# A change to a kernel

A Trainium2 kernel in raw Bass. Each change is traced through the code before it is run; then its result is given, and at the end why.

## The inputs

From the reference program:

~~~python
kernel_name = 'mk_early_fusion_d1_tok_img1024_r4_4831ce'
~~~

The reference program's inputs, by name, type and shape:

~~~text
x: float32 [16, 3, 96, 96]
txt: float32 [16, 32, 256]
L0_tok_cls_token: float32 [1, 1, 256]
L0_tok_cls_pos_embedding: float32 [1, 1, 256]
L0_tok_ln1_g: float32 [768]
L0_tok_ln1_b: float32 [768]
L0_tok_W: float32 [768, 256]
L0_tok_bias: float32 [256]
L0_tok_ln2_g: float32 [256]
L0_tok_ln2_b: float32 [256]
L0_attn_wq: float32 [256, 256]
L0_attn_wk: float32 [256, 256]
L0_attn_wv: float32 [256, 256]
L0_ffn_shared_up: float32 [1, 256, 1024]
L0_ffn_shared_down: float32 [1, 1024, 256]
L0_ffn_routed_up: float32 [8, 256, 1024]
L0_ffn_routed_down: float32 [8, 1024, 256]
L0_ffn_router_w: float32 [256, 8]
~~~

## The kernel

This version passes the check below. Parts that the changes do not touch are left out, as marked.

~~~python
from contextlib import ExitStack
import concourse.bass as bass
from concourse import mybir
F32 = mybir.dt.float32
F32R = mybir.dt.float32r
I32 = mybir.dt.int32
U32 = mybir.dt.uint32
ALU = mybir.AluOpType
ACT = mybir.ActivationFunctionType
AX = mybir.AxisListType
P = 128
NB, NPATCH, NTXT, D, F, NE = 16, 36, 32, 256, 1024, 8
SEQ = 1 + NPATCH + NTXT
T = NB * SEQ
PATCH = 768
EPS = 1e-5
KD = D // P
KF = F // P
TOK = 96
NTOK = NB * NPATCH // TOK
KP = PATCH // P
GB = 4
NG = NB // GB
GT = GB * SEQ
QSCALE = 1.0 / 16.0
NT = -(-T // P)
TPAD = NT * P
ROWS = [min(P, T - P * i) for i in range(NT)]
NBUF_FLAT = 3
LAG = 3
SG = 3
NSG = NT // SG
SN = SG * P
TILES = (2 * T - NE) // P + NE
XW = D + 5
C_TOK, C_EXP, C_GATE = D, D + 1, D + 3
CAP = -(-T // P)
RING = 3
EW = 2 * KD * F
UPW = KD * F
NX = NE + 1
S_VALID, S_RANK, S_THR, S_TILE = 0, NT, NT + NE, NT + NE + CAP
S_TOK = S_TILE + TILES
S_ONE = S_TOK + NT + 1
NSMALL = S_ONE + NE
def fusion_layer(nc, patches, txt, cls_token, cls_pos, ln1_gb, tok_w, tok_bias, ln2_g, ln2_b,
# ... lines 47 to 50 left out
    def sb(name, shape, dt=F32, where=ctx, side="left"):
        return where.enter_context(nc.sbuf_tensor(name, shape, dt, side=side))
    def sem(name):
        return ctx.enter_context(nc.semaphore(name))
    img_d = nc.dram_tensor("img_tokens", [NB * NPATCH, D], F32).ap()
    h2_d = nc.dram_tensor("h_after_attention", [T, D], F32).ap()
    slots_d = nc.dram_tensor("slots", [TILES * P, XW], F32).ap()
    with ctx:
# ... lines 59 to 91 left out
        ring0 = early.enter_context(nc.sbuf_tensor("ring0", [P, 2 * EW], F32))
# ... lines 93 to 103 left out
        vecs = sb("vecs", [TOK, 3, D], where=early)
# ... lines 105 to 107 left out
        clsr = sb("clsr", [1, 3, D], where=early)
        wqk2 = sb("wqk2", [P, 2, 2, KD, D], F32R, where=early)
        wv2 = sb("wv2", [P, 2, KD, D], F32R, where=early)
        rope = sb("rope", [P, 2, SEQ], where=early)
# ... lines 112 to 118 left out
        qks = sb("qks", [P, 2, 2, GT], where=early)
        qsin = sb("qsin", [P, 2, 2, GT], where=early)
# ... lines 121 to 137 left out
        ps = ctx.enter_context(nc.psum_tensor("ps", [P, 8, 512], F32))
        patches_in = [sem(f"patches_in{i}") for i in range(NTOK)]
        tok_w_in, tok_vec_in, consts_in = sem("tok_w_in"), sem("tok_vec_in"), sem("consts_in")
        attn_w_in, cls_in, router_in = sem("attn_w_in"), sem("cls_in"), sem("router_in")
# ... lines 142 to 147 left out
        cls_ready, first_in = sem("cls_ready"), sem("first_in")
        pe_in, rope_in, text_in = sem("pe_in"), sem("rope_in"), sem("text_in")
# ... lines 150 to 153 left out
        a_qks, a_sin = sem("a_qks"), sem("a_sin")
# ... lines 155 to 167 left out
        slots_init, slots_out = sem("slots_init"), sem("slots_out")
# ... lines 169 to 178 left out
        needs = [-(-(P * i + ROWS[i]) // GT) for i in range(NT)]
        def flat_tiles_after(g):
            return [i for i in range(NT) if needs[i] == g]
        flat_bank = [2 + i % 2 if needs[i] < NG - 1 else 4 + 2 * (i % 2) for i in range(NT)]
        hidden_bank, turned_bank = 2, 0
        up_bank, down_bank = (2, 3), (0, 1, 5)
        block = ctx.enter_context(nc.Block())
        def run_steps(eng, step):
            for s in range(-1, 3):
                step(s, s % 2, first=True, x=s >= 0, tr=s >= 0)
            pairs = (TILES - 2 - 3) // 2
            with eng.Fori(0, pairs) as i:
                for c in range(2):
                    step(2 * i + (3 + c), (3 + c) % 2)
            for s in range(3 + 2 * pairs, TILES + 1):
                step(s, s % 2, x=s + 2 < TILES, up=s + 1 < TILES, tr=s < TILES)
        @block.sync
        def _(sp):
            for i in range(NTOK):
                sp.dma_start(xp[:, i, :], patches[TOK * i:TOK * (i + 1), :]).then_inc(patches_in[i], 16)
            for n, v in enumerate((tok_bias, ln2_g, ln2_b)):
                sp.dma_start(vecs[:, n, :], v.partition_broadcast(TOK)).then_inc(tok_vec_in, 16)
            sp.dma_start(clsr[:, 0, :], cls_token).then_inc(cls_in, 16)
            sp.dma_start(clsr[:, 1, :], cls_pos).then_inc(cls_in, 16)
            sp.dma_start(pe[:, :, :], c_pe).then_inc(pe_in, 16)
            sp.dma_start(h[1 + NPATCH:SEQ, :, :], txt.rearrange("b s d -> s b d")).then_inc(text_in, 16)
            for n, w in enumerate((wq, wk)):
                sp.dma_start(wqk[:, n, :, :], w.rearrange("(k p) d -> p k d", p=P)).then_inc(attn_w_in, 16)
            sp.dma_start(wvs[:, :, :], wv.rearrange("(k p) d -> p k d", p=P)).then_inc(attn_w_in, 16)
            sp.dma_start(rope[:, :, :], c_rope).then_inc(rope_in, 16)
            sp.dma_start(small[:, :], c_small).then_inc(consts_in, 16)
            sp.dma_start(rw[:, :, :], router_w.rearrange("(k p) e -> p k e", p=P)).then_inc(router_in, 16)
            sp.wait_ge(cls_ready, 1)
            sp.dma_start(h[0:1, :, :], clsr[0:1, 2:3, :].to_broadcast([1, NB, D])).then_inc(text_in, 16)
            g = 0
            for i in range(NTOK):
                sp.wait_ge(t_done, i + 1)
                sp.dma_start(img_d[TOK * i:TOK * (i + 1), :], tt[:, i % 3, :]).then_inc(img_out[i], 16)
                while g < NG and NPATCH * GB * (g + 1) <= TOK * (i + 1):
                    for j in range(i + 1):
                        sp.wait_ge(img_out[j], 16)
                    sp.dma_start(h[1:1 + NPATCH, GB * g:GB * (g + 1), :],
                                 img_d[NPATCH * GB * g:NPATCH * GB * (g + 1), :].rearrange("(b s) d -> s b d", s=NPATCH)
                                 ).then_inc(h_in[g], 16)
                    g += 1
            sp.wait_ge(empty_row, 1)
            sp.dma_start(slots_d.rearrange("(t p) w -> p t w", p=P),
                         gact[:, 0:1, 0:XW].to_broadcast([P, TILES, XW])).then_inc(slots_init, 16)
            sp.dma_start(out[T:T + P, :], gact[:, 0, 0:D]).then_inc(slots_init, 16)
            for g in range(NG):
                sp.wait_ge(a_h2, g + 1)
                sp.dma_start(h2_d[GT * g:GT * (g + 1), :].rearrange("(b s) d -> s b d", s=SEQ),
                             h[:, GB * g:GB * (g + 1), :]).then_inc(h2_out[g], 16)
                sp.wait_ge(h2_out[g], 16)
                for i in flat_tiles_after(g + 1):
                    if i >= NBUF_FLAT:
                        sp.wait_ge(f_base, i - NBUF_FLAT + 1)
                        sp.wait_ge(f_normed, i - NBUF_FLAT + 1)
                    n = i % NBUF_FLAT
                    sp.dma_start(h2f[0:ROWS[i], n, :], h2_d[P * i:P * i + ROWS[i], :]).then_inc(f_in[n], 16)
            for q in range(NSG - 1):
                sp.wait_ge(s_base, SG * (q + 1))
                sp.dma_start(out[SN * q:SN * (q + 1), :].rearrange("(i p) d -> p i d", p=P),
                             base[:, SG * q:SG * (q + 1), :]).then_inc(base_out, 16)
            sp.wait_ge(slots_out, 16 * 2 * NT)
            for t in range(2):
                sp.dma_start(xg[:, t, :], slots_d[P * t:P * (t + 1), :]).then_inc(x_in[t], 16)
            with sp.Fori(0, (TILES - 3) // 2) as i:
                for c in range(2):
                    sp.wait_ge(x_tr, 2 * i + (1 + c))
                    sp.wait_ge(x_meta, 2 * i + (1 + c))
                    sp.dma_start(xg[:, c, :], slots_d[bass.ds(2 * P * i + P * (2 + c), P), :]).then_inc(x_in[c], 16)
            t = TILES - 1
            sp.wait_ge(x_tr, t - 1)
            sp.wait_ge(x_meta, t - 1)
            sp.dma_start(xg[:, t % 2, :], slots_d[P * t:P * (t + 1), :]).then_inc(x_in[t % 2], 16)
            sp.wait_ge(y_out, 16 * TILES)
        @block.gpsimd
        def _(pool):
            link_count = [0]
            def link(ins):
                link_count[0] += 1
                ins.then_inc(s_pool, 1)
                pool.wait_ge(s_pool, link_count[0])
            def load_weights(n):
                if n < 2 * NX:
                    if n >= 2:
                        pool.wait_ge(w_free, n - 1)
                    pool.dma_start(stage[:, n % 2, :], (w_up, w_dn)[n % 2][n // 2, :, :]).then_inc(w_in[n % 2], 16)
            def tiles_before(x):
                return pool.value_load(tend_int[0:1, x - 1:x], min_val=0, max_val=TILES)
            def split(x, part, c0, c1):
                pool.wait_ge(w_in[part], 16 * (x + 1))
                hi, lo = (ring[:, x % RING, v, UPW * part + c0:UPW * part + c1] for v in range(2))
                link(nc.gpsimd.tensor_scalar(hi, stage[:, part, c0:c1], 1.0, 0.0, ALU.mult, ALU.add))
                return nc.gpsimd.tensor_tensor(lo, stage[:, part, c0:c1], hi.bitcast(F32), ALU.subtract)
            def turn_done(x):
                pool.wait_ge(w_free, 2 * x + 2)
                pool.sem_inc(w_ready, 4)
            def prepare_half(x, part):
                if x > RING and part == 0:
                    pool.wait_ge(ffn_done, tiles_before(x - RING) + 1)
                    pool.sem_inc(slot_free, 1)
                elif x == RING and part == 0:
                    pool.wait_ge(ffn_done, 1)
                split(x, part, 0, UPW).then_inc(w_free, 1)
                if part == 1:
                    turn_done(x)
                load_weights(2 * x + part + 2)
            link(nc.gpsimd.memset(half_neg[:, :], -0.5))
            pool.sem_inc(half_ready, 1)
            nc.gpsimd.memset(hT_n[:, :, :, T:TPAD].bitcast(F32), 0.0).then_inc(pads, 1)
            def root(o, i, n, done):
                nc.gpsimd.tensor_tensor(o, i, half_neg[0:n, 0:o.shape[-1]], ALU.pow).then_inc(done, 1)
            def attention_root(g):
                pool.wait_ge(a_stats, g + 1)
                root(ars[:, g, :], amv[:, g, :, 1], SEQ, a_rstd)
            for k in range(NTOK + 4):
                if k < NTOK:
                    pool.wait_ge(t_stats, k + 1)
                    root(trs[:, k:k + 1], tmv[:, k, 1:2], TOK, t_rstd)
                if k == NTOK + 3:
                    attention_root(1)
                i = k - 4
                if 0 <= i < NTOK:
                    pool.wait_ge(t_norm2, i + 1)
                    o = tt[:, i % 3, :]
                    link(nc.gpsimd.tensor_tensor(o, o, vecs[:, 1, :], ALU.mult))
                    nc.gpsimd.tensor_tensor(o, o, pe[:, i, :], ALU.add).then_inc(t_done, 1)
                if k == NTOK + 1:
                    attention_root(0)
                i = k - 3
                if 0 <= i < NTOK:
                    pool.wait_ge(t_stats2, i + 1)
                    root(trs[:, NTOK + i:NTOK + i + 1], tmv[:, NTOK + i, 1:2], TOK, t_rstd2)
                if k == 3:
                    pool.wait_ge(tok_vec_in, 48)
                    pool.wait_ge(pe_in, 16)
                    link(nc.gpsimd.tensor_tensor(pe[:, :, :], pe[:, :, :],
                                                 vecs[:, 2:3, :].to_broadcast([TOK, NTOK, D]), ALU.add))
                    pool.wait_ge(cls_in, 32)
                    nc.gpsimd.tensor_tensor(clsr[:, 2, :], clsr[:, 0, :], clsr[:, 1, :], ALU.add).then_inc(cls_ready, 1)
                if k in (1, 2):
                    load_weights(k - 1)
            def attention_sin(g):
                if g == 0:
                    pool.wait_ge(rope_in, 16)
                if g >= 1:
                    pool.wait_ge(a_rope, g)
                for n in (1, 0):
                    pool.wait_ge(a_qks, 2 * g + 2 - n)
                    last = nc.gpsimd.tensor_tensor(
                        qsin[:, n, :, :].rearrange("p w (b s) -> p (w b) s", b=GB),
                        qks[:, n, :, :].rearrange("p w (b s) -> p (w b) s", b=GB),
                        rope[:, 1:2, :].to_broadcast([P, 2 * GB, SEQ]), ALU.mult)
                    last.then_inc(a_sin, 1)
            def flat_roots(g):
                for i in flat_tiles_after(g):
                    pool.wait_ge(f_stats, i + 1)
                    root(rs2[0:ROWS[i], i:i + 1], mv2[0:ROWS[i], i, 1:2], ROWS[i], f_rstd)
            def flat_bases(g):
                for i in flat_tiles_after(g):
                    pool.wait_ge(f_normed, i + 1)
                    r = ROWS[i]
                    nc.gpsimd.tensor_tensor(base[0:r, i, :], h2f[0:r, i % NBUF_FLAT, :], hx[0:r, i, 0:D],
                                            ALU.add).then_inc(f_base, 1)
            def shared_piece(n):
                part = n // 2
                last = split(0, part, UPW // 2 * (n % 2), UPW // 2 * (n % 2 + 1))
                if n % 2:
                    last.then_inc(w_free, 1)
                    if n == 3:
                        turn_done(0)
                    load_weights(part + 2)
            attention_root(2)
            attention_sin(0)
            pool.wait_ge(a_w, 1)
            pool.wait_ge(t_mm, NTOK)
            shared_piece(0)
            attention_root(3)
            for g in range(NG):
                if g + 1 < NG:
                    attention_sin(g + 1)
                if g < 3:
                    shared_piece(g + 1)
                flat_roots(g)
                flat_bases(g)
            pool.wait_ge(a_h2, NG)
            for g in range(NG):
                pool.wait_ge(h2_out[g], 16)
            split(1, 0, 0, UPW // 2)
            flat_roots(NG)
            split(1, 0, UPW // 2, UPW).then_inc(w_free, 1)
            load_weights(4)
            flat_bases(NG)
            prepare_half(1, 1)
            pool.wait_ge(slots_init, 32)
            pool.wait_ge(r_slots, 1)
            for i in range(NT):
# ... lines 378 to 386 left out
            for t in range(TILES):
# ... lines 388 to 391 left out
                pool.indirect_dma_start(out, bass.IndirectOffsetOnAxis(ap=dest[:, t:t + 1].bitcast(U32), axis=0),
                                        y_all[:, t, :], None, compute_op=ALU.add).then_inc(y_out, 16)
        @block.scalar
        def _(act):
# ... lines 396 to 410 left out
            def attention_norm(g):
                act.wait_ge(a_rstd, g + 1)
                act.wait_ge(a_norm_in, g + 1)
                if g >= 1:
                    act.wait_ge(a_tr, g)
                for b in range(GB):
                    last = nc.scalar.activation(hn[:, b, :], h[:, GB * g + b, :], ACT.Identity,
                                                bias=anb[:, g, b:b + 1], scale=ars[:, g, b:b + 1])
                last.then_inc(a_normed, 1)
            def attention_copy(g):
                act.wait_ge(a_tr, g + 1)
                if g >= 2:
                    act.wait_ge(a_v, g - 1)
                nc.scalar.activation(hT[:, g % 2, 0, :, :], ps[:, 0:2, 0:GT], ACT.Copy).then_inc(a_hT, 1)
            def attention_halves(g):
                act.wait_ge(a_qk, g + 1)
                if g >= 1:
                    act.wait_ge(a_sin, 2 * g)
                    act.wait_ge(a_rope, g)
                for n in (1, 0):
                    nc.scalar.activation(qks[:, n, :, :], ps[:, 2 + 2 * n:4 + 2 * n, 0:GT], ACT.Copy).then_inc(a_qks, 1)
            def attention_values(g):
                act.wait_ge(a_v, g + 1)
                if g >= 2:
                    act.wait_ge(a_pv, g - 1)
                nc.scalar.activation(vv[:, g % 2, :, :].rearrange("p (a b) d -> p a (b d)", a=2),
                                     ps[0:SEQ, 6:8, :], ACT.Copy).then_inc(a_vs, 1)
            def attention_exp(g):
                act.wait_ge(a_sub, g + 1)
                if g >= 1:
                    act.wait_ge(a_pT, g)
                nc.scalar.activation(pr[:, :, :], sc[:, :, :], ACT.Exp, scale=QSCALE).then_inc(a_exp, 1)
            def flat_high(tiles):
                for i in tiles:
                    act.wait_ge(f_tr, i + 1)
                    nc.scalar.activation(hT_n[:, 0, :, P * i:P * i + ROWS[i]],
                                         ps[:, flat_bank[i], 0:KD * P].rearrange("p (k t) -> p k t", k=KD)[:, :, 0:ROWS[i]],
                                         ACT.Copy).then_inc(f_hi, 1)
            attention_norm(0)
            attention_copy(0)
            attention_norm(1)
            attention_halves(0)
            attention_values(0)
            attention_copy(1)
            attention_norm(2)
            for g in range(NG):
                attention_exp(g)
                if g == NG - 1:
                    flat_high(flat_tiles_after(g - 1))
                if g + 1 < NG:
                    attention_halves(g + 1)
                if g + 2 < NG:
                    attention_copy(g + 2)
                if g + 1 < NG:
                    flat_high(flat_tiles_after(g - 1))
                    attention_values(g + 1)
                if g + 3 < NG:
                    attention_norm(g + 3)
            def shared_act(n0, n1):
                for n in range(n0, n1):
                    act.wait_ge(s_up, n + 1)
                    if n >= 2:
                        act.wait_ge(s_lo, n - 1)
                    nc.scalar.activation(gact[:, n % 2, :], ps[:, up_bank[n % 2], 0:SN], ACT.Gelu).then_inc(s_act, 1)
            act.wait_ge(slots_init, 32)
            def logits_copy(q):
                act.wait_ge(l_turned, q + 1)
                nc.scalar.activation(lturn[:, SN * q:SN * (q + 1)], ps[0:NE, 7, 0:SN], ACT.Copy).then_inc(l_taken, 1)
            shared_act(0, 5)
            flat_high(flat_tiles_after(NG - 1))
            logits_copy(0)
            shared_act(5, 6)
            flat_high(flat_tiles_after(NG)[:-1])
            logits_copy(1)
            flat_high(flat_tiles_after(NG)[-1:])
            shared_act(6, KF)
            logits_copy(2)
# ... lines 488 to 490 left out
            def x_high(s, c, first=False):
                act.wait_ge(x_tr, s + 3)
                if not (first and s < 0):
                    act.wait_ge(e_up, 2 * s + 2)
                nc.scalar.activation(xgT[:, c, 0, :, :], ps[:, 4, 0:KD * P].rearrange("p (k t) -> p k t", k=KD),
                                     ACT.Copy).then_inc(x_hi, 1)
# ... lines 497 to 523 left out
        def _(te):
            def transpose(o, i, n):
                return nc.tensor.transpose(o, i, ident[0:n, 0:n])
            def ring_place(turn):
                return nc.s_assert_within(turn % 4, 0, RING - 1,
                                          skip_runtime_bounds_check_because="eplace is made of a place in the ring")
            te.wait_ge(first_in, 32)
            def tok_transposes(i):
                te.wait_ge(t_normed, i + 1)
                if i >= 2:
                    te.wait_ge(t_aff, i - 1)
                for c in range(KP):
                    last = transpose(ps[:, 2 * (i % 2) + c // 3, TOK * (c % 3):TOK * (c % 3 + 1)],
                                     xp[:, i, P * c:P * (c + 1)], TOK)
                last.then_inc(t_tr, 1)
            def tok_product(i):
                te.wait_ge(t_aff, i + 1)
                if i >= 2:
                    te.wait_ge(t_stats2, i - 1)
                for c in range(KP):
                    last = nc.tensor.matmul(ps[0:TOK, 4 + i % 2, 0:D], xT[:, i % 2, c, :], tw[:, c, :],
                                            start=c == 0, stop=c == KP - 1)
                last.then_inc(t_mm, 1)
# ... lines 547 to 552 left out
            def attention_transposes(g):
                te.wait_ge(a_normed, g + 1)
                if g >= 1:
                    te.wait_ge(a_low, g)
                if g >= 3:
                    te.wait_ge(a_h2, g - 2)
                for b in range(GB):
                    for c in range(KD):
                        last = transpose(ps[:, c, SEQ * b:SEQ * (b + 1)], hn[:, b, P * c:P * (c + 1)], SEQ)
                last.then_inc(a_tr, 1)
            def attention_qk(g):
# ... lines 564 to 574 left out
                last.then_inc(a_qk, 1)
            def attention_v(g):
                if g >= 1:
                    te.wait_ge(a_sub, g)
                    te.wait_ge(a_pTs, g)
                for b in (2, 3, 0, 1):
                    last = split_product(ps[0:SEQ, 6 + b // 2, D * (b % 2):D * (b % 2 + 1)],
                                         [([hT[:, g % 2, v, c, SEQ * b:SEQ * (b + 1)] for v in range(2)],
                                           [wv2[:, v, c, :] for v in range(2)]) for c in range(KD)])
                last.then_inc(a_v, 1)
            def attention_scores(g):
                te.wait_ge(a_rope, g + 1)
                te.wait_ge(a_vs, g + 1)
                for b in range(GB):
                    for c in range(KD):
                        last = nc.tensor.matmul(ps[0:SEQ, 7, SEQ * b:SEQ * (b + 1)], qk[:, c, 0, SEQ * b:SEQ * (b + 1)],
                                                qk[:, c, 1, SEQ * b:SEQ * (b + 1)], start=c == 0, stop=c == KD - 1)
                last.then_inc(a_scores, 1)
            def attention_probs(g):
                te.wait_ge(a_exp, g + 1)
                for b in range(GB):
                    last = transpose(ps[0:SEQ, 6, SEQ * b:SEQ * (b + 1)], pr[:, b, :], SEQ)
                last.then_inc(a_pT, 1)
            def attention_out(g):
                te.wait_ge(a_pTs, g + 1)
                te.wait_ge(a_low, min(g + 3, NG))
                for b in range(GB):
                    last = nc.tensor.matmul(ps[0:SEQ, b // 2, D * (b % 2):D * (b % 2 + 1)], prT[:, b, :],
                                            vv[:, g % 2, b, :], start=True, stop=True)
                last.then_inc(a_pv, 1)
            def flat_transposes(tiles):
                for i in tiles:
                    te.wait_ge(f_normed, i + 1)
                    if flat_bank[i] >= 2:
                        te.wait_ge(a_qks, 2 * NG)
                    if flat_bank[i] == 6:
                        te.wait_ge(a_pTs, NG)
                    if i >= 2:
                        te.wait_ge(f_lo, i - 1)
                    for c in range(KD):
                        last = transpose(ps[:, flat_bank[i], P * c:P * c + ROWS[i]],
                                         hx[0:ROWS[i], i, P * c:P * (c + 1)], ROWS[i])
                    last.then_inc(f_tr, 1)
            def x_transposes(s, c, first=False):
                te.wait_ge(x_in[c], 8 * s + (32 - 8 * c))
                if not (first and s < -1):
                    te.wait_ge(x_lo, s + 2)
                for k in range(KD):
                    last = transpose(ps[:, 4, P * k:P * (k + 1)], xg[:, c, P * k:P * (k + 1)], P)
                last.then_inc(x_tr, 1)
            def x_transposes(s, c, first=False):
                te.wait_ge(x_in[c], 8 * s + (32 - 8 * c))
                if not (first and s < -1):
                    te.wait_ge(x_lo, s + 2)
                for k in range(KD):
                    last = transpose(ps[:, 4, P * k:P * (k + 1)], xg[:, c, P * k:P * (k + 1)], P)
                last.then_inc(x_tr, 1)
            def split_product(o, pairs):
                for n, (a, b) in enumerate(pairs):
                    nc.tensor.matmul(o, a[0], b[0], start=n == 0, stop=False)
                    nc.tensor.matmul(o, a[0], b[1], start=False, stop=False)
                    last = nc.tensor.matmul(o, a[1], b[0], start=False, stop=n == len(pairs) - 1)
                return last
            def router(q):
                te.wait_ge(a_sub, NG)
                te.wait_ge(rws_ready, 1)
                te.wait_ge(f_lo, SG * (q + 1))
                if q >= 1:
                    te.wait_ge(l_taken, q)
                split_product(ps[0:NE, 7, 0:SN],
                              [([rws[:, v, c, :] for v in range(2)],
                                [hT_n[:, v, c, SN * q:SN * (q + 1)] for v in range(2)])
                               for c in range(KD)]).then_inc(l_turned, 1)
            def router_turn():
                te.wait_ge(l_taken, NSG)
                for i in range(NT):
                    last = transpose(ps[:, 7, SN + NE * i:SN + NE * (i + 1)], lturn[:, P * i:P * (i + 1)], NE)
                last.then_inc(logits, 1)
            def shared_up(n0, n1):
                for n in range(n0, n1):
                    q, f = n // KF, n % KF
                    te.wait_ge(f_lo, SG * (q + 1))
                    if n >= 2:
                        te.wait_ge(s_act, n - 1)
                    split_product(ps[:, up_bank[n % 2], 0:SN],
                                  [([ring[:, 0, v, F * c + P * f:F * c + P * (f + 1)] for v in range(2)],
                                    [hT_n[:, v, c, SN * q:SN * (q + 1)] for v in range(2)]) for c in range(KD)]
                                  ).then_inc(s_up, 1)
# ... lines 663 to 677 left out
            def shared_steps(n0, n1):
                for n in range(n0, n1):
                    shared_up(n, n + 1)
                    shared_down(n - LAG, n - LAG + 1)
            attention_transposes(0)
            attention_qk(0)
            attention_v(0)
            attention_transposes(1)
            attention_scores(0)
            for g in range(NG - 1):
                attention_qk(g + 1)
                attention_probs(g)
                if g + 2 < NG:
                    attention_transposes(g + 2)
                flat_transposes(flat_tiles_after(g - 1))
                attention_v(g + 1)
                attention_out(g)
                attention_scores(g + 1)
            flat_transposes(flat_tiles_after(NG - 2))
            attention_probs(NG - 1)
            te.wait_ge(w_ready, 4)
            te.wait_ge(f_lo, len([i for i in range(NT) if needs[i] < NG - 1]))
            shared_up(0, 1)
            attention_out(NG - 1)
            shared_up(1, 3)
            te.wait_ge(pads, 1)
            shared_steps(3, 5)
            flat_transposes(flat_tiles_after(NG - 1))
            router(0)
            shared_steps(5, 7)
            flat_transposes(flat_tiles_after(NG)[:-1])
            router(1)
            flat_transposes(flat_tiles_after(NG)[-1:])
            shared_steps(7, 8)
            router(2)
# ... lines 713 to 717 left out
            for i in range(NT):
                last = nc.tensor.matmul(ps[:, 6, NE * (i + 1):NE * (NT + 1)].rearrange("p (n e) -> p n e", e=NE), ones,
                                        rsel[:, NE * i:NE * (i + 1)].unsqueeze(1).to_broadcast([P, NT - i, NE]),
                                        start=False, stop=i == NT - 1)
            last.then_inc(r_prefix, 1)
# ... lines 723 to 775 left out
        def _(dve):
            v = nc.vector
            link_count = [0]
            def link(ins):
                link_count[0] += 1
                ins.then_inc(s_dve, 1)
                dve.wait_ge(s_dve, link_count[0])
            def tok_stats(i):
                dve.wait_ge(patches_in[i], 16)
                for j in range(2):
                    last = v.bn_stats(tst[:, i, 6 * j:6 * j + 6], xp[:, i, 384 * j:384 * (j + 1)])
                link(last)
                link(v.bn_aggr(tmv[:, i, :], tst[:, i, :]))
                v.tensor_scalar(tmv[:, i, 1:2], tmv[:, i, 1:2], EPS, None, ALU.add).then_inc(t_stats, 1)
            def tok_norm(i):
                dve.wait_ge(t_rstd, i + 1)
                v.tensor_scalar(xp[:, i, :], xp[:, i, :], tmv[:, i, 0:1], trs[:, i:i + 1], ALU.subtract,
                                ALU.mult).then_inc(t_normed, 1)
            def tok_stats2(i):
                dve.wait_ge(t_mm, i + 1)
                if i == 0:
                    dve.wait_ge(tok_vec_in, 48)
                if i >= 3:
                    dve.wait_ge(img_out[i - 3], 16)
                n = NTOK + i
                link(v.tensor_tensor(tt[:, i % 3, :], ps[0:TOK, 4 + i % 2, 0:D], vecs[:, 0, :], ALU.add))
                link(v.bn_stats(tst[:, n, 0:6], tt[:, i % 3, :]))
                link(v.bn_aggr(tmv[:, n, :], tst[:, n, 0:6]))
                v.tensor_scalar(tmv[:, n, 1:2], tmv[:, n, 1:2], EPS, None, ALU.add).then_inc(t_stats2, 1)
            def tok_norm2(i):
                dve.wait_ge(t_rstd2, i + 1)
                v.tensor_scalar(tt[:, i % 3, :], tt[:, i % 3, :], tmv[:, NTOK + i, 0:1], trs[:, NTOK + i:NTOK + i + 1],
                                ALU.subtract, ALU.mult).then_inc(t_norm2, 1)
            cos = rope[:, 0:1, :].to_broadcast([P, 2 * GB, SEQ])
            def attention_front(g):
                dve.wait_ge(h_in[g], 16)
                if g == 0:
                    dve.wait_ge(text_in, 32)
                for b in range(GB):
                    last = v.bn_stats(ast[:, g, b, :], h[:, GB * g + b, :])
                link(last)
                for b in range(GB):
                    last = v.bn_aggr(amv[:, g, b, :], ast[:, g, b, :])
                link(last)
                v.tensor_scalar(amv[:, g, :, 1], amv[:, g, :, 1], EPS, None, ALU.add).then_inc(a_stats, 1)
            def attention_bias(g):
                dve.wait_ge(a_rstd, g + 1)
                v.scalar_tensor_tensor(out=anb[:, g, :], in0=amv[:, g, :, 0], scalar=-1.0, in1=ars[:, g, :],
                                       op0=ALU.mult, op1=ALU.mult).then_inc(a_norm_in, 1)
            def attention_low(g):
                dve.wait_ge(a_hT, g + 1)
                v.tensor_tensor(hT[:, g % 2, 1, :, :], ps[:, 0:2, 0:GT], hT[:, g % 2, 0, :, :].bitcast(F32),
                                ALU.subtract).then_inc(a_low, 1)
            def attention_weights():
                dve.wait_ge(attn_w_in, 48)
                v.tensor_copy(wqk2[:, 0, :, :, :], wqk[:, :, :, :])
                link(v.tensor_copy(wv2[:, 0, :, :], wvs[:, :, :]))
                v.tensor_tensor(wqk2[:, 1, :, :, :], wqk[:, :, :, :], wqk2[:, 0, :, :, :].bitcast(F32), ALU.subtract)
                v.tensor_tensor(wv2[:, 1, :, :], wvs[:, :, :], wv2[:, 0, :, :].bitcast(F32),
                                ALU.subtract).then_inc(a_w, 1)
            def attention_rope(g):
                if g == 0:
                    dve.wait_ge(rope_in, 16)
                else:
                    dve.wait_ge(a_scores, g)
                wide = lambda x: x.rearrange("p w (b s) -> p (w b) s", b=GB)
                for n in (1, 0):
                    dve.wait_ge(a_qks, 2 * g + 2 - n)
                    last = v.tensor_tensor(wide(qk[:, n, :, :]), wide(qks[:, n, :, :]), cos, ALU.mult)
                link(last)
                if 1 <= g < NG - 1:
                    attention_low(g + 1)
                dve.wait_ge(a_sin, 2 * g + 1)
                link(v.tensor_tensor(qk[:, 0, :, :], qk[:, 0, :, :], qsin[:, 1, :, :], ALU.add))
                dve.wait_ge(a_sin, 2 * g + 2)
                v.tensor_tensor(qk[:, 1, :, :], qk[:, 1, :, :], qsin[:, 0, :, :], ALU.subtract).then_inc(a_rope, 1)
            def attention_softmax(g):
                dve.wait_ge(a_scores, g + 1)
                s3 = ps[0:SEQ, 7, 0:GT].rearrange("p (b s) -> p b s", b=GB)
                link(v.tensor_reduce(asm[:, 0, :], s3, AX.X, ALU.max))
                if g >= 1:
                    dve.wait_ge(a_exp, g)
                v.tensor_tensor(sc[:, :, :], s3, asm[:, 0, :].unsqueeze(2).to_broadcast([SEQ, GB, SEQ]),
                                ALU.subtract).then_inc(a_sub, 1)
            def attention_sums(g):
                dve.wait_ge(a_exp, g + 1)
                link(v.tensor_reduce(asm[:, 1, :], pr[:, :, :], AX.X, ALU.add))
                link(v.reciprocal(asm[:, 2, :], asm[:, 1, :]))
            def attention_probs(g):
                dve.wait_ge(a_pT, g + 1)
                if g >= 1:
                    dve.wait_ge(a_pv, g)
                v.tensor_copy(prT[:, :, :], ps[0:SEQ, 6, 0:GT].rearrange("p (b s) -> p b s", b=GB)).then_inc(a_pTs, 1)
            def attention_end(g):
                dve.wait_ge(a_pv, g + 1)
                for b in range(GB):
                    last = v.scalar_tensor_tensor(
                        out=h[:, GB * g + b, :], in0=ps[0:SEQ, b // 2, D * (b % 2):D * (b % 2 + 1)],
                        scalar=asm[:, 2, b:b + 1], in1=h[:, GB * g + b, :], op0=ALU.mult, op1=ALU.add)
                last.then_inc(a_h2, 1)
            def flat_stats(i):
                r = ROWS[i]
                dve.wait_ge(f_in[i % NBUF_FLAT], 16 * (i // NBUF_FLAT + 1))
                link(v.bn_stats(st2[0:r, i, :], h2f[0:r, i % NBUF_FLAT, :]))
                link(v.bn_aggr(mv2[0:r, i, :], st2[0:r, i, :]))
                v.tensor_scalar(mv2[0:r, i, 1:2], mv2[0:r, i, 1:2], EPS, None, ALU.add).then_inc(f_stats, 1)
            def flat_norm(i):
                r = ROWS[i]
                dve.wait_ge(f_rstd, i + 1)
                v.tensor_scalar(hx[0:r, i, 0:D], h2f[0:r, i % NBUF_FLAT, :], mv2[0:r, i, 0:1], rs2[0:r, i:i + 1], ALU.subtract,
                                ALU.mult).then_inc(f_normed, 1)
            def flat_low(tiles):
                for i in tiles:
                    r = ROWS[i]
                    dve.wait_ge(f_hi, i + 1)
                    cols = slice(P * i, P * i + r)
                    v.tensor_tensor(hT_n[:, 1, :, cols],
                                    ps[:, flat_bank[i], 0:KD * P].rearrange("p (k t) -> p k t", k=KD)[:, :, 0:r],
                                    hT_n[:, 0, :, cols].bitcast(F32), ALU.subtract).then_inc(f_lo, 1)
            for k in range(NTOK + 4):
# ... lines 896 to 898 left out
                    tok_norm(k - 1)
                if k == NTOK + 3:
                    attention_low(0)
                if 0 <= k - 4 < NTOK:
                    tok_norm2(k - 4)
                if k == NTOK + 1:
                    attention_front(0)
                if 0 <= k - 3 < NTOK:
                    tok_stats2(k - 3)
                if k == NTOK:
                    attention_weights()
                if k == NTOK + 1:
                    attention_bias(0)
            attention_front(1)
            attention_bias(1)
            dve.wait_ge(consts_in, 16)
            link(v.memset(gact[:, 0, 0:XW], 0.0))
            v.memset(gact[:, 0, C_EXP:C_EXP + 2], -1.0)
            v.tensor_copy(gact[:, 0, C_TOK:C_TOK + 1], small[:, S_TOK + NT:S_TOK + NT + 1]).then_inc(empty_row, 1)
            v.tensor_copy(hx[:, :, C_TOK], small[:, S_TOK:S_TOK + NT])
            dve.wait_ge(router_in, 16)
            link(v.tensor_copy(rws[:, 0, :, :], rw[:, :, :]))
            v.tensor_tensor(rws[:, 1, :, :], rw[:, :, :], rws[:, 0, :, :].bitcast(F32), ALU.subtract).then_inc(rws_ready, 1)
            def shared_parts(n0, n1):
                for n in range(n0, n1):
                    q, f = n // KF, n % KF
                    dve.wait_ge(s_act, n + 1)
                    if q >= 1:
                        dve.wait_ge(s_down, n - KF + 1)
                    link(v.tensor_copy(hid[:, 0, f, :], gact[:, n % 2, :]))
                    v.tensor_tensor(hid[:, 1, f, :], gact[:, n % 2, :], hid[:, 0, f, :].bitcast(F32),
                                    ALU.subtract).then_inc(s_lo, 1)
            def shared_end(i0, i1):
                for i in range(i0, i1):
                    dve.wait_ge(s_down, KF * (i // SG + 1))
                    dve.wait_ge(f_base, i + 1)
                    r = ROWS[i]
                    v.tensor_tensor(base[0:r, i, :], base[0:r, i, :], ps[0:r, down_bank[i % SG], 0:D], ALU.add).then_inc(s_base, 1)
            attention_front(2)
            attention_rope(0)
            attention_low(1)
            attention_bias(2)
            for g in range(NG):
                attention_softmax(g)
                for i in flat_tiles_after(g - 1):
                    flat_norm(i)
                if g == 0:
                    attention_front(3)
                if g == NG - 1:
                    flat_low(flat_tiles_after(g - 1))
                attention_sums(g)
                attention_probs(g)
                if g == NG - 1:
                    dve.wait_ge(slots_init, 32)
                    shared_parts(0, 1)
                    attention_end(g)
                    shared_parts(1, 2)
                if g + 1 < NG:
                    attention_rope(g + 1)
                    if g == 0:
                        attention_bias(3)
                    flat_low(flat_tiles_after(g - 1))
                for i in flat_tiles_after(g):
                    flat_stats(i)
                if g + 1 < NG:
                    attention_end(g)
            for i in flat_tiles_after(NG - 1):
                flat_norm(i)
            shared_parts(2, 3)
            flat_low(flat_tiles_after(NG - 1))
            shared_parts(3, 4)
            for i in flat_tiles_after(NG):
                flat_stats(i)
            for i in flat_tiles_after(NG):
                flat_norm(i)
            shared_parts(4, 5)
            flat_low(flat_tiles_after(NG))
            shared_parts(5, KF)
            n3 = lambda a: a.rearrange("p (n e) -> p n e", e=NE)
            over_e = lambda a: a.unsqueeze(2).to_broadcast([P, NT, NE])
            rank = small[:, S_RANK:S_RANK + NE].unsqueeze(1).to_broadcast([P, NT, NE])
            dve.wait_ge(logits, 1)
            lg = n3(ps[:, 7, SN:SN + NT * NE])
            link(v.tensor_reduce(rsm[:, 0, :], lg, AX.X, ALU.max))
            v.tensor_tensor(n3(rout[:, 0, :]), lg, over_e(rsm[:, 0, :]), ALU.subtract).then_inc(r_sub, 1)
            dve.wait_ge(r_exp, 1)
            link(v.tensor_reduce(rsm[:, 1, :], n3(rout[:, 1, :]), AX.X, ALU.add))
            link(v.reciprocal(rsm[:, 2, :], rsm[:, 1, :]))
            link(v.tensor_tensor(n3(rout[:, 2, :]), n3(rout[:, 1, :]), over_e(rsm[:, 2, :]), ALU.mult))
            for k in range(2):
                pk, gk = rout[:, 2 + k, :], rsm[:, 3 + k, :]
# ... lines 990 to 1034 left out
            link(v.tensor_scalar(ekeep[:, 1, :], etab[0:1, :], 5.0, 5.0, ALU.mult, ALU.add))
            v.tensor_tensor(eplace[:, :], ekeep[:, 0, :], ekeep[:, 1, :], ALU.add).then_inc(r_tiles, 1)
            shared_parts(KF + 4, 2 * KF + 2)
            shared_end(SG, 2 * SG)
            def x_low(s, c, first=False):
                dve.wait_ge(x_in[c], 8 * s + (32 - 8 * c))
                et = etab[:, bass.ds(s + 2, 1)]
                if not (first and s < 0):
                    dve.wait_ge(x_meta, s + 1)
                v.scalar_tensor_tensor(out=junk[:, c, :], in0=xg[:, c, C_EXP:C_EXP + 2], scalar=et,
                                       in1=xg[:, c, C_GATE:C_GATE + 2], op0=ALU.is_equal, op1=ALU.mult,
                                       accum_out=gate[:, bass.ds(s + 2, 1)])
                v.tensor_copy(dest[:, bass.ds(s + 2, 1)], xg[:, c, C_TOK:C_TOK + 1]).then_inc(x_meta, 1)
                dve.wait_ge(x_hi, s + 3)
                v.tensor_tensor(xgT[:, c, 1, :, :], ps[:, 4, 0:KD * P].rearrange("p (k t) -> p k t", k=KD),
                                xgT[:, c, 0, :, :].bitcast(F32), ALU.subtract).then_inc(x_lo, 1)
# ... lines 1051 to 1059 left out
            link(v.tensor_tensor(ytab[:, 0, :], ytab[:, 0, :], ytab[:, 1, :], ALU.max))
            v.tensor_scalar(additions[:, :], ytab[:, 0, :], 1.0, 16.0, ALU.max, ALU.mult).then_inc(r_additions, 1)
            def step(s, c, first=False, x=True, up=True, tr=True):
                if x:
# ... lines 1064 to 1071 left out
                if not (first and s < 1):
                    dve.wait_ge(ffn_done, s + 1)
                    dve.wait_ge(x_meta, s)
                    v.tensor_scalar(y_all[:, bass.ds(s - 1, 1), :].rearrange("p a d -> p (a d)"), ps[:, 5, 0:D],
                                    gate[:, bass.ds(s - 1, 1)], None, ALU.mult).then_inc(y_ready, 1)
            run_steps(dve, step)
def kernel(**inputs):
# ... lines 1079 to 1102 left out
    rope = np.stack([np.cos(angle), np.sin(angle)], 1).astype(f32)
# ... lines 1104 to 1114 left out
    for name, v in arrays.items():
        data[f"in_{name}"] = np.ascontiguousarray(v)
        args[name] = nc.dram_tensor(f"in_{name}", v.shape, F32, kind="ExternalInput").ap()
    args["out"] = nc.dram_tensor("out_tokens", (T + P, D), F32, kind="ExternalOutput").ap()
# ... lines 1119 to 1122 left out
~~~

## The check

Each version is built for the chip and then run in the instruction-level simulator with its race detector on. The run must end, and the outputs must be finite and agree with the reference within bounds. A version can fail by a data race, a semaphore race, a deadlock, NaN or inf, wrong values, a read of memory that it has not written, or a refusal by the build. The simulator fills memory that was never written with NaN and refuses most reads of bytes that still belong to an earlier tile.

## Change 1, to the kernel above

~~~diff
--- before.py
+++ after.py
@@ -196,11 +196,11 @@
         def _(sp):
             for i in range(NTOK):
                 sp.dma_start(xp[:, i, :], patches[TOK * i:TOK * (i + 1), :]).then_inc(patches_in[i], 16)
+            sp.dma_start(pe[:, :, :], c_pe).then_inc(pe_in, 16)
             for n, v in enumerate((tok_bias, ln2_g, ln2_b)):
                 sp.dma_start(vecs[:, n, :], v.partition_broadcast(TOK)).then_inc(tok_vec_in, 16)
             sp.dma_start(clsr[:, 0, :], cls_token).then_inc(cls_in, 16)
             sp.dma_start(clsr[:, 1, :], cls_pos).then_inc(cls_in, 16)
-            sp.dma_start(pe[:, :, :], c_pe).then_inc(pe_in, 16)
             sp.dma_start(h[1 + NPATCH:SEQ, :, :], txt.rearrange("b s d -> s b d")).then_inc(text_in, 16)
             for n, w in enumerate((wq, wk)):
                 sp.dma_start(wqk[:, n, :, :], w.rearrange("(k p) d -> p k d", p=P)).then_inc(attn_w_in, 16)
@@ -297,6 +297,13 @@
                 if k < NTOK:
                     pool.wait_ge(t_stats, k + 1)
                     root(trs[:, k:k + 1], tmv[:, k, 1:2], TOK, t_rstd)
+                if k == 3:
+                    pool.wait_ge(tok_vec_in, 48)
+                    pool.wait_ge(pe_in, 16)
+                    link(nc.gpsimd.tensor_tensor(pe[:, :, :], pe[:, :, :],
+                                                 vecs[:, 2:3, :].to_broadcast([TOK, NTOK, D]), ALU.add))
+                    pool.wait_ge(cls_in, 32)
+                    nc.gpsimd.tensor_tensor(clsr[:, 2, :], clsr[:, 0, :], clsr[:, 1, :], ALU.add).then_inc(cls_ready, 1)
                 if k == NTOK + 3:
                     attention_root(1)
                 i = k - 4
@@ -311,13 +318,6 @@
                 if 0 <= i < NTOK:
                     pool.wait_ge(t_stats2, i + 1)
                     root(trs[:, NTOK + i:NTOK + i + 1], tmv[:, NTOK + i, 1:2], TOK, t_rstd2)
-                if k == 3:
-                    pool.wait_ge(tok_vec_in, 48)
-                    pool.wait_ge(pe_in, 16)
-                    link(nc.gpsimd.tensor_tensor(pe[:, :, :], pe[:, :, :],
-                                                 vecs[:, 2:3, :].to_broadcast([TOK, NTOK, D]), ALU.add))
-                    pool.wait_ge(cls_in, 32)
-                    nc.gpsimd.tensor_tensor(clsr[:, 2, :], clsr[:, 0, :], clsr[:, 1, :], ALU.add).then_inc(cls_ready, 1)
                 if k in (1, 2):
                     load_weights(k - 1)
             def attention_sin(g):
@@ -325,13 +325,12 @@
                     pool.wait_ge(rope_in, 16)
                 if g >= 1:
                     pool.wait_ge(a_rope, g)
-                for n in (1, 0):
+                for n in (1, 0) if g >= 1 else (1,):
                     pool.wait_ge(a_qks, 2 * g + 2 - n)
-                    last = nc.gpsimd.tensor_tensor(
+                    nc.gpsimd.tensor_tensor(
                         qsin[:, n, :, :].rearrange("p w (b s) -> p (w b) s", b=GB),
                         qks[:, n, :, :].rearrange("p w (b s) -> p (w b) s", b=GB),
-                        rope[:, 1:2, :].to_broadcast([P, 2 * GB, SEQ]), ALU.mult)
-                    last.then_inc(a_sin, 1)
+                        rope[:, 1:2, :].to_broadcast([P, 2 * GB, SEQ]), ALU.mult).then_inc(a_sin, 1 if g >= 1 else 2)
             def flat_roots(g):
                 for i in flat_tiles_after(g):
                     pool.wait_ge(f_stats, i + 1)
@@ -359,9 +358,11 @@
             for g in range(NG):
                 if g + 1 < NG:
                     attention_sin(g + 1)
-                if g < 3:
+                if g < NG - 2:
                     shared_piece(g + 1)
                 flat_roots(g)
+                if g == NG - 2:
+                    shared_piece(g + 1)
                 flat_bases(g)
             pool.wait_ge(a_h2, NG)
             for g in range(NG):
@@ -454,16 +455,16 @@
             attention_copy(1)
             attention_norm(2)
             for g in range(NG):
-                attention_exp(g)
                 if g == NG - 1:
                     flat_high(flat_tiles_after(g - 1))
+                attention_exp(g)
                 if g + 1 < NG:
                     attention_halves(g + 1)
                 if g + 2 < NG:
                     attention_copy(g + 2)
                 if g + 1 < NG:
+                    attention_values(g + 1)
                     flat_high(flat_tiles_after(g - 1))
-                    attention_values(g + 1)
                 if g + 3 < NG:
                     attention_norm(g + 3)
             def shared_act(n0, n1):
@@ -689,12 +690,12 @@
                 attention_probs(g)
                 if g + 2 < NG:
                     attention_transposes(g + 2)
+                attention_v(g + 1)
                 flat_transposes(flat_tiles_after(g - 1))
-                attention_v(g + 1)
                 attention_out(g)
                 attention_scores(g + 1)
+            attention_probs(NG - 1)
             flat_transposes(flat_tiles_after(NG - 2))
-            attention_probs(NG - 1)
             te.wait_ge(w_ready, 4)
             te.wait_ge(f_lo, len([i for i in range(NT) if needs[i] < NG - 1]))
             shared_up(0, 1)
@@ -806,7 +807,7 @@
                 dve.wait_ge(t_rstd2, i + 1)
                 v.tensor_scalar(tt[:, i % 3, :], tt[:, i % 3, :], tmv[:, NTOK + i, 0:1], trs[:, NTOK + i:NTOK + i + 1],
                                 ALU.subtract, ALU.mult).then_inc(t_norm2, 1)
-            cos = rope[:, 0:1, :].to_broadcast([P, 2 * GB, SEQ])
+            cos, sin = (rope[:, n:n + 1, :].to_broadcast([P, 2 * GB, SEQ]) for n in range(2))
             def attention_front(g):
                 dve.wait_ge(h_in[g], 16)
                 if g == 0:
@@ -842,6 +843,8 @@
                 for n in (1, 0):
                     dve.wait_ge(a_qks, 2 * g + 2 - n)
                     last = v.tensor_tensor(wide(qk[:, n, :, :]), wide(qks[:, n, :, :]), cos, ALU.mult)
+                if g == 0:
+                    last = v.tensor_tensor(wide(qsin[:, 0, :, :]), wide(qks[:, 0, :, :]), sin, ALU.mult)
                 link(last)
                 if 1 <= g < NG - 1:
                     attention_low(g + 1)
@@ -905,10 +908,9 @@
                     attention_front(0)
                 if 0 <= k - 3 < NTOK:
                     tok_stats2(k - 3)
-                if k == NTOK:
-                    attention_weights()
                 if k == NTOK + 1:
                     attention_bias(0)
+                    attention_weights()
             attention_front(1)
             attention_bias(1)
             dve.wait_ge(consts_in, 16)
~~~

### Trace

1. The diff, hunk by hunk.
- Sync: the `pe` load (`pe_in`) moves ahead of the `vecs` and `clsr` loads.
- Pool token loop: the `k == 3` block (`tok_vec_in`, `pe_in`, `cls_in`, `pe`, `clsr`, `cls_ready`) moves up, just after the `trs` root.
- Pool `attention_sin`: at g = 0 only n = 1 is computed, and `a_sin` rises by 2 at once.
- Pool group loop: `shared_piece(3)` moves after `flat_roots(2)` (`w_free`, `w_ready`, `f_stats`, `f_rstd`).
- ACT group loop: at g = 3, `flat_high(flat_tiles_after(2))` moves before `attention_exp(3)`; for g < 3, `attention_values(g + 1)` moves before `flat_high` (`f_tr`, `f_hi`, `a_exp`, `a_v`, `a_vs`).
- PE: `attention_v(g + 1)` moves before `flat_transposes`; after the loop, `attention_probs(NG - 1)` moves before `flat_transposes(flat_tiles_after(NG - 2))` (banks 2, 3, 6, 7).
- DVE: new name `sin`; a new product into `qsin[:, 0]` in `attention_rope(0)`; `attention_weights()` moves from k = NTOK to after `attention_bias(0)` at k = NTOK + 1.

2. Constants. SEQ = 69, T = 1104, GT = 276, NT = 9, `ROWS[8]` = 80, NG = 4, NTOK = 6. `needs` = ceil of 128, 256, 384, 512, 640, 768, 896, 1024, 1104 over 276 = 1, 1, 2, 2, 3, 3, 4, 4, 4. So `flat_tiles_after` gives 0: none, 1: [0, 1], 2: [2, 3], 3: [4, 5], 4: [6, 7, 8]. `flat_bank` is 2, 3, 2, 3, 4, 6, 4, 6, 4.

3. Sync move. Can a wait count change? `pe_in` has one DMA and the wait is 16; `tok_vec_in` and `cls_in` keep three and two DMAs. None of these starts is preceded by a wait on the sync queue, so every one of them is issued.

4. Pool `k == 3` block. Could its waits now hold something its own producers need? They are on `tok_vec_in` 48, `pe_in` 16 and `cls_in` 32, all from unconditional sync DMAs. The first reader of the summed `pe` is `pe[:, i, :]` at i = 0, so k = 4, and the sum is `link`ed at k = 3. `cls_ready` still follows the `clsr` add. The `link` counts follow program order, which is unchanged in kind. Closed by the k = 4 first use.

5. `attention_sin(0)` and the DVE product. Who writes `qsin[:, 0]` for g = 0? DVE does: `last = v.tensor_tensor(wide(qsin[:, 0, :, :]), wide(qks[:, 0, :, :]), sin, ALU.mult)`, after its own `a_qks` wait of 2 and `rope_in` 16. `link(last)` then waits for it before the subtraction reads `qsin[:, 0]`; VectorE is strict FIFO by the Trainium skill, and the link rests on the last of three DVE writes. Shapes match the Pool form, all operands are SBUF from partition 0, and `sin` is built beside `cos`.

6. `a_sin` counts. After g = 0 the value is 2; DVE waits 1 and 2, both met by the one n = 1 increment. At g = 1 Pool adds 1 twice, DVE waits 3 and 4. ACT in `attention_halves(1)` waits `a_sin` 2 and `a_rope` 1. Could ACT overwrite `qks[:, 0]` while DVE still reads it? `a_rope` 1 is raised after the linked product, which closes it. Pool's overwrite of `qsin[:, 0]` at g = 1 follows `pool.wait_ge(a_rope, g)`. The Trainium skill describes compute semaphores as stepping by 1 and does not say that a step of 2 is refused; no finding is drawn from that.

7. `shared_piece(3)` after `flat_roots(2)`. `flat_roots(2)` waits `f_stats` 3 and 4 (tiles 2, 3), raised by DVE `flat_stats` at g = 2. Does that depend on `w_ready`? PE waits `w_ready` 4 only after its group loop. DVE at g = 2 needs `attention_rope(3)`, fed by `attention_sin(3)` which Pool issues before, and `flat_low([0, 1])`, which needs PE's transposes inside the g = 2 trip. No path back to `w_ready`, and `turn_done(0)` still runs once.

8. ACT and PE inside g < 3, middle trip g = 2. ACT: `attention_exp(2)`, `attention_halves(3)`, then `attention_values(3)` waiting `a_v` 4, then `flat_high([0, 1])` waiting `f_tr` 1, 2. PE: `attention_qk(3)`, `attention_probs(2)`, `attention_v(3)` waiting `a_sub` 3 and `a_pTs` 3, then `flat_transposes([0, 1])` waiting `a_qks` 8. The orders agree: values before flat on both engines, and `a_qks` 8 comes from `attention_halves(3)`, already ahead. `a_pTs` 3 comes from DVE `attention_probs(2)`, which precedes `flat_low([0, 1])`. At g = 0 and g = 1 the flat lists are empty.

9. The last trip, g = 3, on ACT. The order is now `flat_high(flat_tiles_after(2))` = tiles 2, 3, then `attention_exp(3)`. For tile 2 the line is `act.wait_ge(f_tr, i + 1)`, which is `f_tr` >= 3. Who raises `f_tr` to 3? Only `flat_transposes`, once per tile. In the PE loop, g = 2 does tiles 0 and 1, leaving `f_tr` = 2. Tile 2 belongs to `flat_transposes(flat_tiles_after(NG - 2))`, now placed after `attention_probs(NG - 1)`.

10. PE at that point. `attention_probs(3)` begins with `te.wait_ge(a_exp, g + 1)`, so `a_exp` >= 4. `a_exp` is raised only in `attention_exp`: g = 0, 1, 2 give 3, and the fourth is `attention_exp(3)`, which stands behind the `f_tr` wait on the same ACT queue. Does another engine break this? No printed instruction raises `f_tr` or `a_exp` elsewhere, and ACT's and PE's queue waits block what follows. So ACT waits for PE's tile 2 transposes, and PE waits for ACT's `exp(3)`: a cycle. In the version before, each of the two engines had the other order, with exp ahead of flat on ACT and flat ahead of probs on PE, so neither waited on a later line of the other.

11. Consequences elsewhere. DVE at g = 3 does `flat_norm(2)` and `flat_norm(3)`, then `flat_low([2, 3])` waits `f_hi` 3, which ACT never reaches. Pool stalls later at `f_bases` or `a_h2` 4. Nothing else supplies either count.

12. `attention_weights` move. `a_w` is raised after `attention_bias(0)`, whose wait is `a_rstd` 1, from Pool's `attention_root(0)` at k = 7. That needs `a_stats` 1 from `attention_front(0)` earlier in the same DVE trip, and nothing printed up to there waits on `a_w`. The lines of `attention_qk` that use the weights are left out; Pool waits on `a_w` only after its token loop.

13. Weighing. The new `qsin` product and the reworked `a_sin` counts hold in the printed lines. The swap of `flat_high` on ACT and `attention_probs(NG - 1)` on PE makes a circular wait that every schedule meets, and no wrong value or race precedes it in the traced order. The forecast is a deadlock in the last attention group.

Verdict before the run: it deadlocks (chance of passing: 2 in 100).

### Result

The version deadlocked.

~~~text
DeadlockException: Deadlock detected!
simulate(): machine quiescent with 23 timeline(s) still parked — deadlock:
  core 0 I-1070: parked on SemWait { wait: SyncWait { sync_type: semaphore, id: 172, ant_name: Some("f_tr"), wait_mode: sem_ge_imm, wait_value: Some(3), wait_reg: None }, receive_overhead_ns: 8 }
  core 0 I-130: parked on SemWait { wait: SyncWait { sync_type: semaphore, id: 160, ant_name: Some("a_h2"), wait_mode: sem_ge_imm, wait_value: Some(4), wait_reg: None }, receive_overhead_ns: 0 }
  core 0 I-1715: parked on SemWait { wait: SyncWait { sync_type: semaphore, id: 156, ant_name: Some("a_exp"), wait_mode: sem_ge_imm, wait_value: Some(4), wait_reg: None }, receive_overhead_ns: 29 }
  core 0 I-314: parked on SemWait { wait: SyncWait { sync_type: semaphore, id: 168, ant_name: Some("f_stats"), wait_mode: sem_ge_imm, wait_value: Some(5), wait_reg: None }, receive_overhead_ns: 35 }
[cut]
~~~

## Trying a fix

Steps 9 and 10 found it: `f_tr` 3 is ACT in `flat_high`, `a_exp` 4 is PE in `attention_probs(3)`. `f_stats` 5 (Pool) and `a_h2` 4 (sync) follow; the message is cut. Restoring ACT's order keeps attention ahead of flat work, as PE's change does.

~~~diff
--- before.py
+++ after.py
@@ -456,7 +456,7 @@
             attention_norm(2)
             for g in range(NG):
+                attention_exp(g)
                 if g == NG - 1:
                     flat_high(flat_tiles_after(g - 1))
-                attention_exp(g)
                 if g + 1 < NG:
                     attention_halves(g + 1)
~~~

ACT's `attention_exp(3)` needs only `a_sub` 4 and `a_pT` 3, so `a_exp` reaches 4, PE runs `attention_probs(3)`, then transposes tiles 2 and 3. DVE raises `f_normed` 4 before `flat_low` waits on `f_hi`, so no cycle remains. Bank 6 is already drained, since `a_vs` 4 precedes the last scores. No count changes. The remaining risk is a fault after the old stop, where left-out lines matter; it looks small. Chance of passing: 92 in 100.

The patched version passed the check.

The patched version passes; it was not run on a chip. Restoring ACT's order cures the fault and adds no wait. It gives up one part of the change, `flat_high` for tiles 2 and 3 ahead of `attention_exp(3)`; PE's new order stays. The remaining hunks passed together with PE's swap, and no run tested one alone. No other printed place shows the same slip.

## Why change 1 failed

The rule comes from the code: each engine's queue stops at a `wait_ge` until it is met, so two queues that each put the increment the other waits for behind their own wait never move. Before the change, PE issued the transposes of tiles 2 and 3 and ACT issued its last exp without either needing the other's later line. Either swap alone leaves no such pair in the printed lines; the two together close the cycle.

A chip would be harmed too: the Trainium skill's page on debugging hangs lists unsatisfiable semaphore waits as a cause, and TensorE pulls only weight loads ahead. No chip run was made.

The trace in hindsight. The trace's forecast was right; steps 9 and 10 decided it. Step 11 is false in "Pool stalls later at `f_bases` or `a_h2` 4": no printed line names a semaphore `f_bases` (the code waits on `f_base`), and Pool at g = 3 meets `flat_roots(3)` first, whose wait is `f_stats` 5. The parked `a_h2` 4 fits the sync queue's `sp.wait_ge(a_h2, g + 1)`; Pool's own `a_h2` wait lies behind `f_stats` 5. Step 6 left the `a_sin` step of 2 open; the patched version keeps it and passes. Step 12 noted that `attention_qk` is partly left out; the finding does not rest on it.

To carry over. When stages are reordered on engine queues, check that no queue waits on an increment which, through the waits of the other queues, can come only after an increment that the first queue issues later. Here, ACT's flat/exp order had to be read against PE's flat/probs order.
